# Transformer layer with edge-biased attention over each graph node's edges

A Trainium2 kernel in raw Bass, and a series of changes to it. Each change is traced through the code, then its result is given.

The first phase normalizes and projects the rows of x to queries, keys and values, orders the edges with one-hot matmuls and scatters them as records in blocks of GROUP = 8 slots. The second phase walks tiles of 128 rows and, inside a tile, groups of 8 slots, whose keys and values are gathered into a ring of three buffers in `region_a`. For each group the vector engine multiplies keys by queries, the tensor engine sums half of the products through `scT_ps` and `sc_ps` in `bank[0]`, and the vector engine sums the other half, adds the bias and keeps a running maximum. The scalar engine takes exponentials, it and the vector engine weight the values, and the tensor engine sums them; the output projection, second norm and feed-forward of earlier tiles run in between. Each engine has its own queue, and counted semaphores with the registers `groups` and `now` order them.

## The inputs

The reference program's inputs, by name, type and shape:

~~~text
x: float32 [4096, 512]
src: int32 [131072]
dst: int32 [131072]
edge_attr_8: float32 [131072, 8]
L0_gnn_Wq: float32 [512, 512]
L0_gnn_bq: float32 [512]
L0_gnn_Wk: float32 [512, 512]
L0_gnn_bk: float32 [512]
L0_gnn_Wv: float32 [512, 512]
L0_gnn_bv: float32 [512]
L0_gnn_Wo: float32 [512, 512]
L0_gnn_bo: float32 [512]
L0_gnn_ln1_g: float32 [512]
L0_gnn_ln1_b: float32 [512]
L0_gnn_ln2_g: float32 [512]
L0_gnn_ln2_b: float32 [512]
L0_gnn_W1: float32 [512, 1024]
L0_gnn_b1: float32 [1024]
L0_gnn_W2: float32 [1024, 512]
L0_gnn_b2: float32 [512]
~~~

## The kernel

This version passes the check below. Parts that the changes do not touch are left out, as marked.

~~~python
from contextlib import ExitStack
import concourse.bass as bass
from concourse import mybir
F32 = mybir.dt.float32
BF16 = mybir.dt.bfloat16
I32 = mybir.dt.int32
I16 = mybir.dt.int16
ALU = mybir.AluOpType
ACT = mybir.ActivationFunctionType
AX = mybir.AxisListType
P = 128
HEADS = 8
GROUP = 8
SUB = GROUP // 2
STREAMS = 8
SIDE = STREAMS // 2
REC = 12
LO = 64
EPS = 1e-5
PAIRS = GROUP // 2
PEEL = 5
RING = 3
FRONT = PEEL * GROUP
PAD_BIAS = -3.0e38
FLOOR = -1.0e38
TINY = 1.0e-30
HBUF = 4
RESET_AT = 240
SEED = float(0x5F3759DF - (1 << 31))
WHOLE = 12582912.0
NO_COL = 1 << 20
def layer_kernel(nc, x, src, dst, edge_bias, Wq, bq, Wk, bk, Wv, bv, Wo, bo, ln1_g, ln1_b,
                 ln2_g, ln2_b, W1, b1, W2, b2, out):
    L, C = x.shape
    E = src.shape[0]
    HID = W1.shape[1]
    D = C // HEADS
    NT = L // P
    KT = C // P
    HT = HID // P
    HI = L // LO
    COLS = E // P
    STEPS = COLS // STREAMS
    SPI = STEPS // NT
    TB = COLS // P
    RPP = L // P
    NAREA = (E // GROUP + 6 * L) // PEEL
    NBLK = NAREA * PEEL
    SH = SUB * HEADS
    FOLD = P // SH
    PADN = 80
    SCALE = float(D) ** -0.5
# ... lines 53 to 56 left out
    srcT = nc.dram_tensor("srcT", [COLS, P], I16, kind="Internal").ap()
    hiT = nc.dram_tensor("hiT", [COLS, P], I16, kind="Internal").ap()
    records = nc.dram_tensor("records", [NBLK * GROUP, REC], F32, kind="Internal").ap()
    row_info = nc.dram_tensor("row_info", [L, 4], F32, kind="Internal").ap()
    row_key = nc.dram_tensor("row_key", [L], F32, kind="Internal").ap()
    bias_rows = nc.dram_tensor("bias_rows", [3, 3 * C], BF16, kind="Internal").ap()
    q_rows = nc.dram_tensor("q_rows", [L, C], F32, kind="Internal").ap()
    x_rows = nc.dram_tensor("x_rows", [L, 2 * C], F32, kind="Internal").ap()
    kv = nc.dram_tensor("kv", [L, 2 * C], F32, kind="Internal").ap()
    blocks = records.rearrange("(n g) r -> n (g r)", g=GROUP)
    areas = records.rearrange("(n g) r -> n (g r)", g=FRONT)
    with ExitStack() as ctx:
        def sb(name, shape, dt=F32):
            return ctx.enter_context(nc.sbuf_tensor(name, shape, dt))
        def sem(name):
            return ctx.enter_context(nc.semaphore(name))
        HALF = GROUP * 2 * C
        region_a = sb("region_a", [P, RING * HALF])
        KV = [region_a[:, r * HALF:(r + 1) * HALF].rearrange("p (s c) -> p s c", s=GROUP) for r in range(RING)]
        pos_a = [0]
        def early(words):
            v = region_a[:, pos_a[0]:pos_a[0] + words]
            pos_a[0] += words
            return v
# ... lines 81 to 97 left out
        REGION_C = 17536
        region_c = sb("region_c", [P, REGION_C])
        pos_c = [0]
        def part(words):
            v = region_c[:, pos_c[0]:pos_c[0] + words]
            pos_c[0] += words
            return v
# ... lines 105 to 137 left out
        rec_all = part(4 * FRONT * REC).rearrange("p (s r) -> p s r", r=REC)
        x_w = part(2 * C)
        turned_in, turned_out = part(C), part(C)
        att, z2n = turned_in, turned_in
        attT, z2T = turned_out, part(C)
        s_all, z2 = part(2 * C), part(C)
        hT = part(HID)
        prods = part(GROUP * C).rearrange("p (s c) -> p s c", s=GROUP)
        vw = part(GROUP * C).rearrange("p (s c) -> p s c", s=GROUP)
        scT_sb, vT_sb = part(P), part(C)
        assert max(used_sort, pos_c[0]) <= REGION_C
        pos_i = [sb(f"pos_i{i}", [P, STREAMS], I32) for i in range(2)]
        part_i = sb("part_i", [P, 1], I32)
        part_f = sb("part_f", [P, 1])
        side_i = sb("side_i", [P, 1], I32)
        side_f = sb("side_f", [P, 1])
        ones_bf = sb("ones_bf", [3, P], BF16)
        ident = sb("ident", [P, P])
        fold = sb("fold", [P, SH])
        quarter_f = sb("quarter_f", [P, 1])
        quarter_i = sb("quarter_i", [P, 1], I32)
        eps_t = sb("eps_t", [P, 1])
        offs = sb("offs", [HI, 1])
        ng_f = sb("ng_f", [NT, 1])
        ng_i = sb("ng_i", [NT, 1], I32)
        counts = sb("counts", [1, NT + 1], I32)[:, :]
        ln1_cols = sb("ln1_cols", [P, 2, KT])
        ln2_cols = sb("ln2_cols", [P, 2, KT])
        b1_col = sb("b1_col", [P, HT])
        b1_half = sb("b1_half", [P, HT])
# ... lines 168 to 182 left out
        out_idx = sb("out_idx", [P, 1], I32)
        sc = sb("sc", [P, GROUP + 1, HEADS])
        pr = sb("pr", [P, GROUP + 2, HEADS])
        m_run = sb("m_run", [P, HEADS])
        l_run = sb("l_run", [P, HEADS])
        l_inv = sb("l_inv", [P, HEADS])
        singles = [ctx.enter_context(nc.psum_tensor(f"bank{i}", [P, 512], F32)) for i in range(4)]
        wide_ps = [ctx.enter_context(nc.psum_tensor(f"wide{b}", [P, 2, 512], F32)) for b in range(2)]
        bank = [singles[0], wide_ps[1][:, 0, :], singles[1], singles[2], singles[3], wide_ps[0][:, 0, :], wide_ps[0][:, 1, :], wide_ps[1][:, 1, :]]
        hist_ps = bank[3][0:HI, :]
        count_ps = bank[0][:, 0:SIDE * LO]
        turn_ps = bank[2]
        rows_ps = bank[0][:, SIDE * LO:SIDE * LO + NT * 4]
        qkv_ps = [bank[3], bank[4], bank[3]]
        scT_ps, sc_ps = bank[0][:, 0:P], bank[0][:, P:P + SH]
        vT_ps, acc_ps = bank[1], bank[7]
        wo_ps, q_ps = turn_ps, bank[3]
        h_ps = bank[5:7]
        y_ps, pv_ps = h_ps[0], bank[4][:, 0:(GROUP - 4) * HEADS].rearrange("p (s h) -> p s h", h=HEADS)
        names = """kv00 kv01 kv02 kv03 kv10 kv11 kv12 kv13 kv20 kv21 kv22 kv23 more_loaded rec_loaded src_loaded edges_loaded weights_loaded consts_a pad_ready
            table_cleared bias_cut bias_out bias_in hist_in hist_turned keys_ready turned turned_sb turned_out onehots_free onehots_ready hist_done prefix_in
            prefix_out info_ready info_out keys_loaded srcb0 srcb1 srcb_used hit_ready g_done sel_free oh1_ready
            counted1 table_ready pos_ready rec_ready scat0 scat1 x_loaded stats1 std1 z1_ready z1_turned z1_sb x_out
            qkv_done qkv_sb qkv_out place_ready placed rows_ready ng_turned ng_ready ng_out phase1_dve phase1_act
            phase1_pe weights2 q_loaded xb_ready xb_loaded cols_ready cols_free row_ready prods_ready scT_ready
            scT_sb_ready sc_summed sc_ready p_ready v_pair0 v_pair1 v_pair2 v_pair3 summed0 summed1 summed2 summed3 landed0 landed1 landed2 landed3 vT_sb_ready acc_ready acc_taken
            att_ready att_turned
            att_sb wo_done z2_ready z2_turned z2_sb h_done0 h_done1 h_act0 h_act1 h_ready0 h_ready1 y_done y_taken out_ready out_sent consts_c
            s_ready quiet restarted pool_held dve_held sp_held""".split()
        S = {n: sem(n) for n in names}
        SRCB = [S["srcb0"], S["srcb1"]]
        SCAT = [S["scat0"], S["scat1"]]
        DMA_COUNTS = [S[f"kv{r}{pair}"] for r in range(RING) for pair in range(PAIRS)] + [S["more_loaded"]]
        H_ACT, H_READY = [S["h_act0"], S["h_act1"]], [S["h_ready0"], S["h_ready1"]]
        H_DONE = [S["h_done0"], S["h_done1"]]
        LANDED = [S[f"landed{pair}"] for pair in range(PAIRS)]
        V_READY = [S[f"v_pair{pair}"] for pair in range(PAIRS)]
        SUMMED = [S[f"summed{pair}"] for pair in range(PAIRS)]
        KVS = [[S[f"kv{h}{pair}"] for pair in range(PAIRS)] for h in range(RING)]
        block = ctx.enter_context(nc.Block())
        def load_count(eng, t):
            return eng.value_load(counts[0:1, bass.ds(t, 1)], min_val=3, max_val=NBLK)
        def count_after(eng, t):
            return load_count(eng, eng.snap(nc.s_assert_within(t + 1, 1, NT, skip_runtime_bounds_check_because="t is a tile")))
        def tiles(eng):
            if eng.engine == mybir.EngineType.PE:
                return nc.Fori(0, NT, engines=[eng.engine], hint_back_edge=True)
            return nc.Fori(0, NT, engines=[eng.engine], head_slot={eng.engine: 0})
        def further(eng, n, body):
            with eng.If(n > 3):
                with nc.Fori(3, n, engines=[eng.engine], head_slot={eng.engine: 0} if eng.engine == mybir.EngineType.PE else None) as i:
                    body(i)
            eng.nop()
        @block.sync
        def _(sp):
# ... lines 238 to 256 left out
            for to, of in ((srcT, qx_row), (hiT, kv_row)):
                sp.dma_start(to.rearrange("(b c) e -> c b e", c=P),
                             of.bitcast(I16)[:, 0:COLS].rearrange("p (b e) -> p b e", b=TB)).then_inc(S["turned_out"], 16)
            sp.wait_ge(S["info_ready"], 1)
            sp.dma_start(row_info.rearrange("(h l) w -> h (l w)", h=HI),
# ... lines 262 to 276 left out
            def load_chunks(st, b):
                sp.wait_ge(S["srcb_used"], st + 1)
                sp.dma_start(srcb[b], chunk[bass.ds(st, 1), :].broadcast_to([P, STREAMS * P])).then_inc(SRCB[b], 16)
                for side in range(2):
                    of = slice(side * SIDE * P, (side + 1) * SIDE * P)
                    sp.dma_start(hib[b][side * HI:(side + 1) * HI, :], chunk_hi[bass.ds(st, 1), of].broadcast_to([HI, SIDE * P])).then_inc(SRCB[b], 16)
            sp.dma_start(x_in, x[0:P, :]).then_inc(S["x_loaded"], 16)
            for b in range(2):
                load_chunks(b, b)
            with tiles(sp) as it:
                sp.wait_ge(S["xb_ready"], it + 1)
                sp.dma_start(x_rows[bass.ts(it, P), :], xb_row).then_inc(S["x_out"], 16)
                for j in range(2, SPI):
# ... lines 290 to 301 left out
            with nc.allow_non_contiguous_dma(reason="one word a tile"):
                sp.wait_ge(S["ng_ready"], 1)
                sp.dma_start(counts[0:1, 0:NT], ng_i[:, :]).then_inc(S["ng_out"], 16)
            sp.wait_ge(S["phase1_pe"], 1)
            sp.wait_ge(S["phase1_dve"], 1)
            sp.dma_start(Wo_sb, Wo.rearrange("(k p) n -> p k n", p=P)).then_inc(S["weights2"], 16)
            sp.dma_start(W1_sb, W1.rearrange("(k p) n -> p k n", p=P)).then_inc(S["weights2"], 16)
            sp.dma_start(W2_sb, W2.rearrange("(k p) n -> p k n", p=P)).then_inc(S["weights2"], 16)
            sp.wait_ge(S["ng_out"], 16)
            ring, since, need, n_resets, count, coming = (
# ... lines 312 to 315 left out
            def arrived(r):
# ... lines 317 to 326 left out
                for pair in range(PAIRS):
                    sp.wait_ge(KVS[r][pair], sp.snap(need))
                    sp.sem_inc(LANDED[pair], 1)
                sp.sem_inc(S["cols_free"], 1)
# ... lines 331 to 345 left out
        def _(pool):
            def hold(semaphore, value):
                pool.wait_ge(semaphore, value)
                pool.sem_inc(S["pool_held"], 1)
# ... lines 350 to 373 left out
            pool.wait_ge(S["ng_out"], 16)
            pool.wait_ge(S["phase1_pe"], 1)
            pool.wait_ge(S["rows_ready"], 1)
            names = "groups now ring side off page_left late pages since n_resets n_late n_row n_sent n_x count ahead left".split()
# ... lines 378 to 381 left out
            pool.reg_mov(now, 1)
            def take_rows(to, of):
                pool.tensor_copy(to, of).then_inc(S["row_ready"], 1)
                pool.reg_add(n_row, n_row, 1)
                hold(S["row_ready"], pool.snap(n_row))
            def load_tile(u):
                pool.indirect_dma_start(rec_all[:, u * FRONT:(u + 1) * FRONT, :].rearrange("p s r -> p (s r)"), None, areas,
                                        bass.IndirectOffsetOnAxis(ap=row_w[:, 1:2].bitcast(I32), axis=0)).then_inc(S["rec_loaded"], 16)
                pool.indirect_dma_start(row_q[:, u * C:(u + 1) * C], None, q_rows,
                                        bass.IndirectOffsetOnAxis(ap=row_w[:, 0:1].bitcast(I32), axis=0)).then_inc(S["q_loaded"], 16)
            def load_x(u):
                take_rows(row_x[:, :], tile_row(u)[:, 0:1])
                pool.indirect_dma_start(x_w, None, x_rows, bass.IndirectOffsetOnAxis(ap=row_x[:, 0:1], axis=0)).then_inc(S["xb_loaded"], 16)
            def send(u):
                pool.indirect_dma_start(out, bass.IndirectOffsetOnAxis(ap=out_idx[:, 0:1], axis=0), s_all[:, u * C:(u + 1) * C], None).then_inc(S["out_sent"], 16)
            def tile_row(u):
                return row_all[:, u, :].rearrange("p a w -> p (a w)").bitcast(I32)
            def late_page(t):
                take_rows(row_l[:, :].bitcast(I32), tile_row(bass.ds(t, 1)))
                with pool.If(pool.snap(pages) > 0):
                    pool.tensor_scalar(page[:, :], page[:, :], 1.0, None, ALU.add).then_inc(S["row_ready"], 1)
                with pool.Else():
                    pool.memset(page[:, :], 1.0).then_inc(S["row_ready"], 1)
                pool.reg_add(pages, pages, 1)
                pool.reg_add(n_row, n_row, 1)
                hold(S["row_ready"], pool.snap(n_row))
                pool.tensor_scalar(past[:, :], row_l[:, 2:3], page[:, 0:1], float(NAREA - 1), ALU.is_le, ALU.mult).then_inc(S["row_ready"], 1)
                pool.reg_add(n_row, n_row, 1)
                hold(S["row_ready"], pool.snap(n_row))
                pool.tensor_scalar(area_i[:, :], row_l[:, 1:2].bitcast(I32), page[:, 0:1], past[:, 0:1], ALU.add, ALU.max).then_inc(S["row_ready"], 1)
                pool.reg_add(n_row, n_row, 1)
                hold(S["row_ready"], pool.snap(n_row))
                pool.reg_add(n_late, n_late, 1)
                def load(at):
                    pool.indirect_dma_start(rec_all[:, at * FRONT:(at + 1) * FRONT, :].rearrange("p s r -> p (s r)"), None, areas,
                                            bass.IndirectOffsetOnAxis(ap=area_i[:, 0:1], axis=0)).then_inc(S["more_loaded"], 16)
# ... lines 418 to 425 left out
            def reset():
                with pool.If(pool.snap(since) >= RESET_AT):
                    pool.reg_add(n_resets, n_resets, 1)
                    hold(S["quiet"], pool.snap(n_resets))
                    pool.drain()
                    pool.dma_reset(range(DMA_COUNTS[0].num, DMA_COUNTS[-1].num + 1))
                    pool.sem_clear(range(DMA_COUNTS[0].num, DMA_COUNTS[-1].num + 1))
                    pool.reg_mov(n_late, 0)
                    pool.reg_mov(since, 0)
                    pool.drain().then_inc(S["restarted"], 1)
                pool.reg_add(since, since, 1)
            def take_cols(r, of):
                pool.tensor_copy(cols[r][:, :], rec_all[:, bass.ds(pool.snap(of, min_val=0, max_val=4 * FRONT - GROUP), GROUP), HEADS].bitcast(I32)
                                 ).then_inc(S["cols_ready"], 1)
            def gathers(r):
                if r == 0:
# ... lines 442 to 460 left out
            def tail_rows(t):
                with pool.If(t > 3):
                    pool.reg_add(n_sent, n_sent, 1)
                    hold(S["out_ready"], pool.snap(n_sent))
                    with pool.If(pool.snap(side) > 0):
                        send(1)
                    with pool.Else():
                        send(0)
                pool.nop()
            def tail_input(t):
                with pool.If(t > 1):
                    pool.reg_add(n_x, n_x, 1)
                    hold(S["s_ready"], pool.snap(n_x))
                    load_x(bass.ds(pool.snap(nc.s_assert_within(t - 2, 0, NT - 3, skip_runtime_bounds_check_because="the If has t > 1")), 1))
                pool.nop()
# ... lines 476 to 529 left out
        def _(act):
# ... lines 531 to 540 left out
            with tiles(act) as it:
                def table(j):
                    st = it * SPI + j
                    act.wait_ge(S["counted1"], st + 1)
                    act.wait_ge(S["g_done"], st)
                    act.copy(table_sb, count_ps).then_inc(S["table_ready"], 1)
                def fill(j):
                    st = it * SPI + j
                    act.wait_ge(SCAT[j % 2], (it * (SPI // 2) + j // 2) * 16 * STREAMS)
                    act.copy(rec_w[j % 2][:, :, 0:HEADS],
                             edge_sb[:, bass.ds(st * (STREAMS * HEADS), STREAMS * HEADS)].rearrange("p (s h) -> p s h", s=STREAMS)
                             )
                    act.copy(rec_w[j % 2][:, :, HEADS:HEADS + 1].rearrange("p s o -> p (s o)").bitcast(I32),
                             dst_i[:, bass.ds(st * STREAMS, STREAMS)]).then_inc(S["rec_ready"], 1)
                act.wait_ge(S["stats1"], it + 1)
                act.activation(std[:, :], mv[:, 1:2], ACT.Sqrt, bias=eps_t[:, :]).then_inc(S["std1"], 1)
                table(0)
                fill(0)
# ... lines 559 to 564 left out
                def keep(w):
                    act.wait_ge(S["qkv_done"], it * 3 + w + 1)
                    act.activation(rows[w], qkv_ps[w][:, :], ACT.Copy, scale=SCALE if w == 0 else 1.0).then_inc(S["qkv_sb"], 1)
                for j in range(1, SPI):
                    table(j)
# ... lines 570 to 589 left out
            def take_scT():
                act.wait_ge(S["scT_ready"], now)
                act.wait_ge(S["sc_summed"], groups)
                act.copy(scT_sb, scT_ps).then_inc(S["scT_sb_ready"], 1)
            def take_vT():
                act.wait_ge(SUMMED[3], now)
                act.wait_ge(S["acc_ready"], groups)
                act.copy(vT_sb, vT_ps[:, :]).then_inc(S["vT_sb_ready"], 1)
            def exponents():
                act.wait_ge(S["sc_ready"], now)
                act.activation(pv_ps, sc[:, 3:GROUP - 1, :], ACT.Exp)
                act.activation(pr[:, 0:GROUP + 1, :], sc[:, :, :], ACT.Exp).then_inc(S["p_ready"], 1)
                act.drain()
            def weigh(pair, reg, freed, t=None, first=False):
                v_part = region_a[:, bass.ds(act.snap(reg, min_val=0, max_val=(RING - 1) * HALF), HALF)].rearrange("p (s c) -> p s c", s=GROUP)
                act.wait_ge(SUMMED[pair], freed)
                for s in (2 * pair, 2 * pair + 1):
                    if s == 1:
                        if first:
                            with act.If(t > 0):
                                take_vT()
                        else:
                            take_vT()
                    for hd in range(HEADS):
                        of = slice(hd * D, (hd + 1) * D)
                        last = act.activation(vw[:, s, of], v_part[:, s, C + hd * D:C + (hd + 1) * D], ACT.Copy, scale=pr[:, s + 1, hd:hd + 1])
                last.then_inc(V_READY[pair], 1)
            def turn_att(k):
                act.wait_ge(S["att_turned"], k)
                act.copy(attT, turn_ps[:, :]).then_inc(S["att_sb"], 1)
            def turn_z2(k):
                act.wait_ge(S["z2_turned"], k + 1)
                for c in range(KT):
                    last = act.activation(z2T[:, c * P:(c + 1) * P], turn_ps[:, c * P:(c + 1) * P], ACT.Identity,
                                          bias=ln2_cols[:, 1, c:c + 1], scale=ln2_cols[:, 0, c:c + 1])
                last.then_inc(S["z2_sb"], 1)
            def hidden(k, a):
                if a == 0:
                    act.wait_ge(S["y_done"], k)
                act.wait_ge(H_DONE[a], k)
                for c in range(HT // 2):
                    ps = h_ps[a][:, c * P:(c + 1) * P]
                    half_b = b1_half[:, a * HT // 2 + c:a * HT // 2 + c + 1]
                    act.activation(hT[:, a * HID // 2 + c * P:a * HID // 2 + (c + 1) * P], ps, ACT.Identity, bias=half_b, scale=0.5)
                    last = act.activation(ps, ps, ACT.Tanh, bias=half_b, scale=0.5)
                last.then_inc(H_ACT[a], 1)
# ... lines 636 to 682 left out
        def _(dve):
            def hold(semaphore, value):
                dve.wait_ge(semaphore, value)
                dve.sem_inc(S["dve_held"], 1)
            dve.wait_ge(S["consts_a"], 3)
            dve.tensor_copy(iota_f[:, :], iota_i[:, :])
            dve.tensor_copy(part_f[:, :], part_i[:, :])
            dve.tensor_copy(rid_f[:, :], rid_i[:, :])
# ... lines 691 to 694 left out
            dve.drain()
            dve.tensor_scalar(quarter_i[:, :], part_i[:, :], FOLD.bit_length() - 1, None, ALU.arith_shift_right)
            dve.drain()
            dve.tensor_copy(quarter_f[:, :], quarter_i[:, :])
            dve.tensor_scalar(side_i[:, :], part_i[:, :], HI - 1, None, ALU.bitwise_and)
            dve.drain()
            dve.tensor_copy(side_f[:, :], side_i[:, :])
            dve.tensor_scalar(shifted[:, :], iota_f[:, :], -float(HI), part_f[:, 0:1], ALU.add, ALU.is_equal)
            dve.tensor_scalar(fold[:, :], iota_f[:, 0:SH], quarter_f[:, 0:1], None, ALU.is_equal)
            dve.tensor_scalar(ident[:, :], iota_f[:, :], part_f[:, 0:1], None, ALU.is_equal)
            dve.tensor_scalar(tri[:, :], iota_f[:, :], part_f[:, 0:1], None, ALU.is_lt)
            dve.tensor_scalar(triT[:, :], iota_f[:, :], part_f[:, 0:1], None, ALU.is_gt)
            dve.wait_ge(S["src_loaded"], 16)
            dve.tensor_copy(src_f, int_a)
            dve.tensor_scalar(int_b, int_a, LO.bit_length() - 1, None, ALU.arith_shift_right)
            dve.drain()
            dve.tensor_copy(hi_f, int_b)
            dve.tensor_copy(hi_b, int_b)
            dve.drain()
            dve.tensor_scalar(int_b, int_a, LO - 1, None, ALU.bitwise_and)
            dve.drain()
            dve.tensor_copy(lo_b, int_b)
            dve.tensor_copy(bins[:, :, :], iota_f[:, 0:LO].unsqueeze(2).broadcast_to([P, LO, STREAMS]))
            dve.drain()
            dve.drain().then_inc(S["keys_ready"], 1)
            def one_hots(b, c0):
                dve.tensor_tensor(hi_oh[b][:, :, :], hi_b[:, bass.ds(c0, STREAMS)].unsqueeze(1).broadcast_to([P, HI, STREAMS]),
                                  bins[:, 0:HI, :], ALU.is_equal)
                return dve.tensor_tensor(lo_oh[b][:, :, :], lo_b[:, bass.ds(c0, STREAMS)].unsqueeze(1).broadcast_to([P, LO, STREAMS]),
                                         bins[:, :, :], ALU.is_equal)
# ... lines 725 to 782 left out
            def hits(b, n):
                dve.wait_ge(SRCB[b], n * 48)
                dve.tensor_scalar(hitT[b], hib[b], side_f[:, 0:1], None, ALU.is_equal).then_inc(S["hit_ready"], 1)
            hits(0, 1)
            with tiles(dve) as it:
# ... lines 788 to 817 left out
                dve.tensor_tensor(xb_row[:, 0:C], x_in, bo_all, ALU.add)
                dve.tensor_tensor(xb_row[:, C:2 * C], x_in, b2_all, ALU.add).then_inc(S["xb_ready"], 1)
                step(0)
                dve.wait_ge(S["std1"], it + 1)
# ... lines 822 to 836 left out
                dve.scalar_tensor_tensor(tile_info[:, :, :], iota_f[:, 0:NT].unsqueeze(2).broadcast_to([P, NT, 4]), rank_t,
                                         info_sb[:, bass.ds(it, 1), :].broadcast_to([P, NT, 4]), ALU.is_equal, ALU.mult).then_inc(S["place_ready"], 1)
                for j in range(2, SPI):
                    step(j)
# ... lines 841 to 857 left out
            for r in (groups, at, was, off, front, late, q_at, older, oldest, sent):
                dve.reg_mov(r, 0)
            dve.reg_mov(now, 1)
            for sem_of in ("v_pair1", "v_pair2"):
                dve.sem_inc(S[sem_of], RING)
            dve.sem_inc(S["s_ready"], 1)
            dve.sem_inc(S["acc_taken"], 2)
            def slots(reg):
                return region_a[:, bass.ds(dve.snap(reg, min_val=0, max_val=(RING - 1) * HALF), HALF)].rearrange("p (s c) -> p s c", s=GROUP)
            def heads(ap):
                return ap.rearrange("p (h d) -> p h d", h=HEADS)
            def products():
                kv_in = slots(at)
                dve.wait_ge(S["scT_ready"], groups)
                for pair in range(PAIRS):
                    of = slice(2 * pair, 2 * pair + 2)
                    dve.wait_ge(LANDED[pair], now)
                    last = dve.tensor_tensor(prods[:, of, :], kv_in[:, of, 0:C],
                                             q_ps[:, :].unsqueeze(1).broadcast_to([P, 2, C]), ALU.mult)
                    if pair == 1:
                        last.then_inc(S["prods_ready"], 1)
            def weigh():
                kv_in = slots(was)
                dve.wait_ge(S["p_ready"], groups)
                for s in range(2, GROUP - 2, 2):
                    dve.wait_ge(SUMMED[s // 2], groups)
                    dve.tensor_tensor(vw[:, s:s + 2, :].rearrange("p s (h d) -> p s h d", h=HEADS),
                                      kv_in[:, s:s + 2, C:2 * C].rearrange("p s (h d) -> p s h d", h=HEADS),
                                      pv_ps[:, s - 2:s, :].unsqueeze(3).broadcast_to([P, 2, HEADS, D]),
                                      ALU.mult).then_inc(V_READY[s // 2], 1)
            def scale():
                dve.wait_ge(S["acc_ready"], groups)
                dve.tensor_tensor(heads(acc_ps[:, :]), heads(acc_ps[:, :]), pr[:, 0, :].unsqueeze(2).broadcast_to([P, HEADS, D]),
                                  ALU.mult).then_inc(S["acc_taken"], 1)
            def add_weights():
                dve.tensor_tensor(pr[:, GROUP + 1, :], l_run[:, :], pr[:, 0, :], ALU.mult)
                dve.drain()
                dve.tensor_reduce(l_run[:, :], pr[:, 1:GROUP + 2, :].rearrange("p s h -> p h s"), AX.X, ALU.add)
            def first_weights():
                dve.tensor_reduce(l_run[:, :], pr[:, 1:GROUP + 1, :].rearrange("p s h -> p h s"), AX.X, ALU.add)
            def finish(k):
                dve.tensor_scalar(l_inv[:, :], l_run[:, :], TINY, None, ALU.max)
                dve.drain()
                dve.reciprocal(l_inv[:, :], l_inv[:, :])
                dve.drain()
                dve.wait_ge(S["z2_turned"], k)
                dve.wait_ge(S["acc_ready"], groups)
                dve.tensor_tensor(heads(att), heads(acc_ps[:, :]), l_inv[:, :].unsqueeze(2).broadcast_to([P, HEADS, D]), ALU.mult).then_inc(S["att_ready"], 1)
                dve.drain().then_inc(S["acc_taken"], 1)
            def softmax(bias):
                far = sc[:, SUB + 1:, :]
                dve.tensor_reduce(far, prods[:, SUB:, :].rearrange("p s (h d) -> p s h d", h=HEADS), AX.X, ALU.add)
                dve.drain()
                dve.tensor_tensor(far, far, bias[:, SUB:, :], ALU.add)
                dve.wait_ge(S["sc_summed"], groups)
                dve.tensor_tensor(sc[:, 1:SUB + 1, :], sc_ps.rearrange("p (s h) -> p s h", s=SUB), bias[:, 0:SUB, :], ALU.add)
                dve.drain()
                dve.tensor_reduce(m_run[:, :], sc[:, :, :].rearrange("p s h -> p h s"), AX.X, ALU.max)
                dve.drain()
                dve.tensor_tensor(sc[:, :, :], sc[:, :, :], m_run[:, :].unsqueeze(1).broadcast_to([P, GROUP + 1, HEADS]),
                                  ALU.subtract).then_inc(S["sc_ready"], 1)
                dve.drain()
            def silu(k, a):
                of = slice(a * HID // 2, (a + 1) * HID // 2)
                dve.wait_ge(H_ACT[a], k)
                dve.scalar_tensor_tensor(hT[:, of], h_ps[a][:, :], 1.0, hT[:, of], ALU.add, ALU.mult).then_inc(H_READY[a], 1)
            def summed(reg):
                return s_all[:, bass.ds(dve.snap(reg, min_val=0, max_val=C), C)]
            def take_y(k, s_w):
                dve.wait_ge(S["y_done"], k + 1)
                dve.tensor_tensor(s_w, s_w, y_ps[:, :], ALU.add).then_inc(S["y_taken"], 1)
                dve.drain()
            def last_norm(u, s_w):
                dve.bn_stats(stats[:, :], s_w)
                dve.drain()
                dve.bn_aggr(mv[:, 2:4], stats[:, :])
                dve.drain()
                inverse_root(1)
                dve.tensor_copy(out_idx[:, :], row_all[:, u, 0].bitcast(I32))
                dve.tensor_scalar(s_w, s_w, mv[:, 2:3], rstd[:, 1:2], ALU.subtract, ALU.mult)
                dve.drain().then_inc(S["out_ready"], 1)
            def inverse_root(of):
                dve.tensor_scalar(var_w[:, :], mv[:, 2 * of + 1:2 * of + 2], EPS, None, ALU.add)
                dve.drain()
# ... lines 942 to 950 left out
            def middle(k):
                dve.wait_ge(S["xb_loaded"], k * 16)
                dve.wait_ge(S["wo_done"], k)
                dve.tensor_tensor(z2, wo_ps[:, :], x_w[:, 0:C], ALU.add)
                dve.drain()
                dve.bn_stats(stats[:, :], z2)
                dve.drain()
                dve.bn_aggr(mv[:, 0:2], stats[:, :])
                dve.drain()
                inverse_root(0)
                dve.tensor_scalar(z2n, z2, mv[:, 0:1], rstd[:, 0:1], ALU.subtract, ALU.mult).then_inc(S["z2_ready"], 1)
            def residual(s_w):
                dve.tensor_tensor(s_w, z2, x_w[:, C:2 * C], ALU.add).then_inc(S["s_ready"], 1)
                dve.drain()
            def body(t, stage):
                if stage == 0:
                    hold(S["q_loaded"], t * 16 + 16)
                    dve.tensor_copy(q_ps[:, :], row_q[:, bass.ds(dve.snap(q_at, min_val=0, max_val=C), C)])
                    dve.drain()
                products()
                if stage == 0:
                    with dve.If(t > 0):
                        weigh()
                        scale()
                        add_weights()
                        dve.drain()
                    with dve.If(t > 2):
                        dve.reg_add(oldest, oldest, 1)
                        silu(dve.snap(oldest), 1)
                    dve.memset(sc[:, 0, :], FLOOR)
                    dve.drain()
                else:
                    weigh()
                    dve.tensor_copy(sc[:, 0, :], m_run[:, :])
                if stage == 1:
                    with dve.If(t > 2):
                        take_y(dve.snap(oldest), summed(dve.snap(dve.snap(q_at) * -1 + C)))
                    with dve.If(t > 0):
                        finish(t)
                    first_weights()
# ... lines 991 to 1049 left out
            def half(u):
                return s_all[:, (u % 2) * C:(u % 2 + 1) * C]
# ... lines 1052 to 1072 left out
        def _(pe):
# ... lines 1074 to 1083 left out
            def count(b):
                for s in range(SIDE):
                    for side in range(2):
                        last = pe.matmul(count_ps[side * HI:(side + 1) * HI, s * LO:(s + 1) * LO], hi_oh[b][:, :, side * SIDE + s],
                                         lo_oh[b][:, :, side * SIDE + s], start=False, stop=True, skip_group_check=True)
                return last
# ... lines 1090 to 1100 left out
            pe.wait_ge(S["prefix_in"], 1)
            pe.matmul(turn_ps[0:HI, 0:1], triT[0:HI, 0:HI], offs[:, :], start=True, stop=True).then_inc(S["prefix_out"], 1)
            pe.wait_ge(S["info_ready"], 1)
            pe.matmul(bank[0][:, 0:SIDE * LO + NT * 4], zeros_bf[:, 0:P], zeros_bf[:, 0:SIDE * LO + NT * 4], start=True, stop=True)
# ... lines 1105 to 1111 left out
            with tiles(pe) as it:
                def place():
                    pe.wait_ge(S["place_ready"], it + 1)
                    pe.matmul(rows_ps, place_oh, tile_info[:, :, :].rearrange("p t w -> p (t w)"), start=False, stop=True,
                              skip_group_check=True).then_inc(S["placed"], 1)
                def step(j):
                    st = it * SPI + j
# ... lines 1119 to 1132 left out
                def project(w):
                    pe.wait_ge(S["qkv_sb"], it * 3 + w // 2)
                    pe.matmul(qkv_ps[w][:, :], ones_bf[:, :], bias_bf[:, w * C:(w + 1) * C], start=True, stop=False)
                    for c in range(KT):
                        last = pe.matmul(qkv_ps[w][:, :], zT1[:, c * P:(c + 1) * P], Wqkv[:, w, c, :],
                                         start=False, stop=c == KT - 1)
                    last.then_inc(S["qkv_done"], 1)
# ... lines 1140 to 1152 left out
            pe.wait_ge(S["z1_sb"], NT)
            pe.transpose(turn_ps[0:NT, 0:P], widest, ident[:, :]).then_inc(S["ng_turned"], 1)
            pe.wait_ge(S["qkv_done"], 3 * NT)
            pe.sem_inc(S["phase1_pe"], 1)
            pe.wait_ge(S["qkv_sb"], 3 * NT)
            pe.wait_ge(S["sel_free"], STEPS + 1)
            pe.wait_ge(S["ng_out"], 16)
            groups, now, ahead, count, coming, older, oldest = (pe.alloc_register(f"pe_{n}") for n in ("groups", "now", "ahead", "count", "coming", "older", "oldest"))
            pe.reg_mov(older, 0)
            pe.reg_mov(oldest, 0)
            pe.reg_mov(groups, 0)
            pe.reg_mov(now, 1)
            pe.reg_mov(ahead, RING)
            for sem_of in ("y_taken", "y_done", "z2_turned", "acc_ready", "summed0", "summed1", "summed2", "summed3"):
                pe.sem_inc(S[sem_of], 1)
            prod_cols = prods[:, 0:SUB, :].rearrange("p s (h j i) -> p i (s h) j", h=HEADS, j=FOLD)
            def sum_d():
                pe.wait_ge(S["scT_sb_ready"], groups)
                pe.wait_ge(S["sc_ready"], groups)
                pe.wait_ge(S["prods_ready"], now)
                for i in range(D // FOLD):
                    last = pe.matmul(scT_ps, prod_cols[:, i, :], ident[:, :], start=i == 0, stop=i == D // FOLD - 1, is_transpose=True)
                last.then_inc(S["scT_ready"], 1)
            def turn_scores():
                pe.wait_ge(S["scT_sb_ready"], now)
                pe.matmul(sc_ps, scT_sb, fold[:, :], start=True, stop=True).then_inc(S["sc_summed"], 1)
            def sum_v(pair):
                if pair == 0:
                    pe.wait_ge(S["vT_sb_ready"], groups)
                pe.wait_ge(V_READY[pair], ahead)
                for s in (2 * pair, 2 * pair + 1):
                    for c in range(KT):
                        last = pe.matmul(vT_ps[:, c * P:(c + 1) * P], vw[:, s, c * P:(c + 1) * P], ident[:, :],
                                         start=s == 0 and c == 0, stop=s == GROUP - 1, is_transpose=True,
                                         skip_group_check=True)
                last.then_inc(SUMMED[pair], 1)
            def turn_sum(first=False):
                pe.wait_ge(S["vT_sb_ready"], groups)
                pe.wait_ge(S["acc_taken"], groups)
                for c in range(KT):
                    last = pe.matmul(acc_ps[:, c * P:(c + 1) * P], vT_sb[:, c * P:(c + 1) * P], ident[:, :],
                                     start=first and c == 0, stop=c == KT - 1, is_transpose=True, skip_group_check=True)
                last.then_inc(S["acc_ready"], 1)
            def turn_att(k):
                pe.wait_ge(S["att_ready"], k)
                for c in range(KT):
                    last = pe.transpose(turn_ps[:, c * P:(c + 1) * P], att[:, c * P:(c + 1) * P], ident[:, :])
                last.then_inc(S["att_turned"], 1)
            def out_proj(k):
                pe.wait_ge(S["weights2"], 48)
                pe.wait_ge(S["att_sb"], k)
                for c in range(KT):
                    last = pe.matmul(wo_ps[:, :], attT[:, c * P:(c + 1) * P], Wo_sb[:, c, :], start=c == 0, stop=c == KT - 1)
                last.then_inc(S["wo_done"], 1)
            def turn_z2(k):
                pe.wait_ge(S["z2_ready"], k)
                for c in range(KT):
                    last = pe.transpose(turn_ps[:, c * P:(c + 1) * P], z2n[:, c * P:(c + 1) * P], ident[:, :])
                last.then_inc(S["z2_turned"], 1)
            def up(k, a):
                if a == 0:
                    pe.wait_ge(S["z2_sb"], k)
                    pe.wait_ge(S["y_taken"], k)
                for m in range(a * HT // 2, (a + 1) * HT // 2):
                    for c in range(KT):
                        last = pe.matmul(h_ps[m // 4][:, (m % 4) * P:(m % 4 + 1) * P], W1_sb[:, c, m * P:(m + 1) * P],
                                         z2T[:, c * P:(c + 1) * P], start=c == 0, stop=c == KT - 1)
                last.then_inc(H_DONE[a], 1)
            def down(k, a):
                pe.wait_ge(H_READY[a], k)
                for m in range(a * HT // 2, (a + 1) * HT // 2):
                    last = pe.matmul(y_ps[:, :], hT[:, m * P:(m + 1) * P], W2_sb[:, m, :], start=m == 0, stop=m == HT - 1)
                if a == 1:
                    last.then_inc(S["y_done"], 1)
            def body(t, stage):
                if stage == 1:
                    with pe.If(t > 1):
                        pe.reg_add(older, older, 1)
                        turn_z2(pe.snap(older))
                    pe.nop()
                sum_d()
                if stage == 0:
                    with pe.If(t > 0):
                        turn_sum()
                    turn_scores()
                    with pe.If(t > 0):
                        sum_v(0)
                        sum_v(1)
                        sum_v(2)
                        sum_v(3)
                        with pe.If(t > 2):
                            pe.reg_add(oldest, oldest, 1)
                            down(pe.snap(oldest), 0)
                    with pe.If(t > 2):
                        down(pe.snap(oldest), 1)
                    pe.nop()
                else:
                    if stage == 1:
                        with pe.If(t > 0):
                            turn_sum()
                    else:
                        turn_sum(stage == 2)
                    turn_scores()
                    sum_v(0)
                    sum_v(1)
                    if stage == 2:
                        pe.reg_mov(coming, count_after(pe, t))
                    sum_v(2)
                    sum_v(3)
                if stage == 1:
                    with pe.If(t > 1):
                        up(pe.snap(older), 0)
# ... lines 1265 to 1301 left out
_INS = ["x", "src", "dst", "edge_attr_8"] + ["L0_gnn_" + n for n in (
    "Wq", "bq", "Wk", "bk", "Wv", "bv", "Wo", "bo", "ln1_g", "ln1_b", "ln2_g", "ln2_b", "W1", "b1", "W2", "b2")]
def kernel(**inputs):
# ... lines 1305 to 1310 left out
    for name in _INS:
        a = _np.ascontiguousarray(inputs[name])
        arrays[f"in_{name}_dram"] = a
        args.append(nc.dram_tensor(f"in_{name}_dram", a.shape, _mybir.dt.from_np(a.dtype), kind="ExternalInput").ap())
    shape = inputs["x"].shape
    args.append(nc.dram_tensor("out_0_dram", shape, _mybir.dt.float32, kind="ExternalOutput").ap())
# ... lines 1317 to 1320 left out
~~~

## The check

Each version is built for the chip and then run in the instruction-level simulator with its race detector on. The run must end, and the outputs must be finite and agree with the reference within bounds. A version can fail by a data race (a PSUM bank conflict among them), a semaphore race, a deadlock, NaN or inf, wrong values, a read of memory that it has not written, or a refusal by the build. The simulator fills memory that was never written with NaN and refuses most reads of bytes that still belong to an earlier tile.

## Change 1, to the kernel above

~~~diff
--- before.py
+++ after.py
@@ -194,7 +194,7 @@
         turn_ps = bank[2]
         rows_ps = bank[0][:, SIDE * LO:SIDE * LO + NT * 4]
         qkv_ps = [bank[3], bank[4], bank[3]]
-        scT_ps, sc_ps = bank[0][:, 0:P], bank[0][:, P:P + SH]
+        scT_ps, sc_ps = bank[0][:, 0:P], bank[0][:, P:P + 2 * SH]
         vT_ps, acc_ps = bank[1], bank[7]
         wo_ps, q_ps = turn_ps, bank[3]
         h_ps = bank[5:7]
@@ -905,12 +905,10 @@
                 dve.tensor_tensor(heads(att), heads(acc_ps[:, :]), l_inv[:, :].unsqueeze(2).broadcast_to([P, HEADS, D]), ALU.mult).then_inc(S["att_ready"], 1)
                 dve.drain().then_inc(S["acc_taken"], 1)
             def softmax(bias):
-                far = sc[:, SUB + 1:, :]
-                dve.tensor_reduce(far, prods[:, SUB:, :].rearrange("p s (h d) -> p s h d", h=HEADS), AX.X, ALU.add)
-                dve.drain()
-                dve.tensor_tensor(far, far, bias[:, SUB:, :], ALU.add)
+                dve.tensor_reduce(sc_ps[:, SH:], prods[:, SUB:, :].rearrange("p s (h d) -> p (s h) d", h=HEADS), AX.X, ALU.add)
+                dve.drain()
                 dve.wait_ge(S["sc_summed"], groups)
-                dve.tensor_tensor(sc[:, 1:SUB + 1, :], sc_ps.rearrange("p (s h) -> p s h", s=SUB), bias[:, 0:SUB, :], ALU.add)
+                dve.tensor_tensor(sc[:, 1:GROUP + 1, :], sc_ps.rearrange("p (s h) -> p s h", s=GROUP), bias, ALU.add)
                 dve.drain()
                 dve.tensor_reduce(m_run[:, :], sc[:, :, :].rearrange("p s h -> p h s"), AX.X, ALU.max)
                 dve.drain()
@@ -1175,7 +1173,7 @@
                 last.then_inc(S["scT_ready"], 1)
             def turn_scores():
                 pe.wait_ge(S["scT_sb_ready"], now)
-                pe.matmul(sc_ps, scT_sb, fold[:, :], start=True, stop=True).then_inc(S["sc_summed"], 1)
+                pe.matmul(sc_ps[:, 0:SH], scT_sb, fold[:, :], start=True, stop=True).then_inc(S["sc_summed"], 1)
             def sum_v(pair):
                 if pair == 0:
                     pe.wait_ge(S["vT_sb_ready"], groups)
~~~

The change widens `sc_ps` to 2 * SH columns, has `softmax` reduce the far half of `prods` into its upper columns, and adds the bias in one instruction over all GROUP slots. Two things are to be checked: whether the reduction into `sc_ps[:, SH:]` never overlaps another engine's access to `bank[0]`, and whether `sc_ps` holds all GROUP slots in `bias` order when read.

With C = 512, the width of `q_ps`, D // FOLD is 64 // 4 = 16. `products` posts `prods_ready` at `pair == 1`, so the tensor engine may run the 16 transposes of `sum_d` into `scT_ps` while the vector engine goes on with pairs 2 and 3. `take_scT` then reads `scT_ps`, and `turn_scores` writes `sc_ps[:, 0:SH]`. All of this is `bank[0]` on 128 partitions, and so is the new reduction into `sc_ps[:, SH:]`.

The matmul of `turn_scores` posts only `sc_summed`, and `softmax` waits for `sc_summed` below the reduction; the drain between them empties only the vector engine. The Trainium skill, page "PSUM — Partial Sum Buffer", states that two engines on one bank and quadrant collide even at disjoint columns.

The slot order is right: 2 * SH = 64 columns are 8 slots of 8 heads, `fold` filling slots 0 to 3 and the reduction slots 4 to 7. The write to `sc_ps[:, SH:]` still races the matmul's write to `bank[0]`.

Verdict: it fails with a data race.

Result: the version failed with a data race.

~~~text
PsumBankConflict: PSUM bank conflict (core 0): DVE WRITE(bank0) and the earlier PE WRITE(bank0) both use PSUM bank 0, partitions 0-31, and nothing orders them: the earlier instruction is PE instruction #3753 and engine DVE is only synchronized with PE instructions through #3736. Two engines may not access one 2048-byte PSUM bank within the same 32-partition quadrant at the same time, reads included and whether or not their bytes overlap (here partitions 0-127 on PE and 0-127 on DVE): the bank is one single-ported RAM per partition and the hardware does not arbitrate. On trn2 the NEFF runs to completion and NRT reports TRAINIUM_NC_ERROR_TYPE_PSUM_COLLISION (NRT_EXEC_COMPLETED_WITH_ERR, code 1004), a colliding read can return corrupted data and a colliding Activation or DVE write is mostly dropped; measured for every pairing of a PE write, an Activation read or write and a DVE read or write in one block, clean across quadrants and across banks. Order the two with a semaphore wait, or put them on different banks. (neuron-cc's scheduler fences such pairs, in a pass concourse does not run; Tile serializes the accesses to each PSUM bank.)
[cut]
~~~

## Change 2, to the kernel above

~~~diff
--- before.py
+++ after.py
@@ -144,7 +144,7 @@
         hT = part(HID)
         prods = part(GROUP * C).rearrange("p (s c) -> p s c", s=GROUP)
         vw = part(GROUP * C).rearrange("p (s c) -> p s c", s=GROUP)
-        scT_sb, vT_sb = part(P), part(C)
+        scT_sb, vT_sb = part(2 * P), part(C)
         assert max(used_sort, pos_c[0]) <= REGION_C
         pos_i = [sb(f"pos_i{i}", [P, STREAMS], I32) for i in range(2)]
         part_i = sb("part_i", [P, 1], I32)
@@ -194,7 +194,7 @@
         turn_ps = bank[2]
         rows_ps = bank[0][:, SIDE * LO:SIDE * LO + NT * 4]
         qkv_ps = [bank[3], bank[4], bank[3]]
-        scT_ps, sc_ps = bank[0][:, 0:P], bank[0][:, P:P + SH]
+        scT_ps, sc_ps = bank[0][:, 0:2 * P], bank[0][:, 2 * P:2 * P + 2 * SH]
         vT_ps, acc_ps = bank[1], bank[7]
         wo_ps, q_ps = turn_ps, bank[3]
         h_ps = bank[5:7]
@@ -204,7 +204,7 @@
             prefix_out info_ready info_out keys_loaded srcb0 srcb1 srcb_used hit_ready g_done sel_free oh1_ready
             counted1 table_ready pos_ready rec_ready scat0 scat1 x_loaded stats1 std1 z1_ready z1_turned z1_sb x_out
             qkv_done qkv_sb qkv_out place_ready placed rows_ready ng_turned ng_ready ng_out phase1_dve phase1_act
-            phase1_pe weights2 q_loaded xb_ready xb_loaded cols_ready cols_free row_ready prods_ready scT_ready
+            phase1_pe weights2 q_loaded xb_ready xb_loaded cols_ready cols_free row_ready prods_a prods_b scT_ready
             scT_sb_ready sc_summed sc_ready p_ready v_pair0 v_pair1 v_pair2 v_pair3 summed0 summed1 summed2 summed3 landed0 landed1 landed2 landed3 vT_sb_ready acc_ready acc_taken
             att_ready att_turned
             att_sb wo_done z2_ready z2_turned z2_sb h_done0 h_done1 h_act0 h_act1 h_ready0 h_ready1 y_done y_taken out_ready out_sent consts_c
@@ -218,6 +218,7 @@
         LANDED = [S[f"landed{pair}"] for pair in range(PAIRS)]
         V_READY = [S[f"v_pair{pair}"] for pair in range(PAIRS)]
         SUMMED = [S[f"summed{pair}"] for pair in range(PAIRS)]
+        PRODS = [S["prods_a"], S["prods_b"]]
         KVS = [[S[f"kv{h}{pair}"] for pair in range(PAIRS)] for h in range(RING)]
         block = ctx.enter_context(nc.Block())
         def load_count(eng, t):
@@ -874,8 +875,8 @@
                     dve.wait_ge(LANDED[pair], now)
                     last = dve.tensor_tensor(prods[:, of, :], kv_in[:, of, 0:C],
                                              q_ps[:, :].unsqueeze(1).broadcast_to([P, 2, C]), ALU.mult)
-                    if pair == 1:
-                        last.then_inc(S["prods_ready"], 1)
+                    if pair % 2:
+                        last.then_inc(PRODS[pair // 2], 1)
             def weigh():
                 kv_in = slots(was)
                 dve.wait_ge(S["p_ready"], groups)
@@ -905,12 +906,8 @@
                 dve.tensor_tensor(heads(att), heads(acc_ps[:, :]), l_inv[:, :].unsqueeze(2).broadcast_to([P, HEADS, D]), ALU.mult).then_inc(S["att_ready"], 1)
                 dve.drain().then_inc(S["acc_taken"], 1)
             def softmax(bias):
-                far = sc[:, SUB + 1:, :]
-                dve.tensor_reduce(far, prods[:, SUB:, :].rearrange("p s (h d) -> p s h d", h=HEADS), AX.X, ALU.add)
-                dve.drain()
-                dve.tensor_tensor(far, far, bias[:, SUB:, :], ALU.add)
                 dve.wait_ge(S["sc_summed"], groups)
-                dve.tensor_tensor(sc[:, 1:SUB + 1, :], sc_ps.rearrange("p (s h) -> p s h", s=SUB), bias[:, 0:SUB, :], ALU.add)
+                dve.tensor_tensor(sc[:, 1:GROUP + 1, :], sc_ps.rearrange("p (s h) -> p s h", s=GROUP), bias, ALU.add)
                 dve.drain()
                 dve.tensor_reduce(m_run[:, :], sc[:, :, :].rearrange("p s h -> p h s"), AX.X, ALU.max)
                 dve.drain()
@@ -978,7 +975,6 @@
                         dve.reg_add(oldest, oldest, 1)
                         silu(dve.snap(oldest), 1)
                     dve.memset(sc[:, 0, :], FLOOR)
-                    dve.drain()
                 else:
                     weigh()
                     dve.tensor_copy(sc[:, 0, :], m_run[:, :])
@@ -1165,17 +1161,22 @@
             pe.reg_mov(ahead, RING)
             for sem_of in ("y_taken", "y_done", "z2_turned", "acc_ready", "summed0", "summed1", "summed2", "summed3"):
                 pe.sem_inc(S[sem_of], 1)
-            prod_cols = prods[:, 0:SUB, :].rearrange("p s (h j i) -> p i (s h) j", h=HEADS, j=FOLD)
-            def sum_d():
-                pe.wait_ge(S["scT_sb_ready"], groups)
-                pe.wait_ge(S["sc_ready"], groups)
-                pe.wait_ge(S["prods_ready"], now)
+            prod_cols = prods.rearrange("p s (h j i) -> p i (s h) j", h=HEADS, j=FOLD)
+            def sum_d(a):
+                if a == 0:
+                    pe.wait_ge(S["scT_sb_ready"], groups)
+                    pe.wait_ge(S["sc_ready"], groups)
+                pe.wait_ge(PRODS[a], now)
                 for i in range(D // FOLD):
-                    last = pe.matmul(scT_ps, prod_cols[:, i, :], ident[:, :], start=i == 0, stop=i == D // FOLD - 1, is_transpose=True)
-                last.then_inc(S["scT_ready"], 1)
+                    last = pe.matmul(scT_ps[:, a * P:(a + 1) * P], prod_cols[:, i, a * SH:(a + 1) * SH], ident[:, :],
+                                     start=i == 0, stop=i == D // FOLD - 1, is_transpose=True)
+                if a == 1:
+                    last.then_inc(S["scT_ready"], 1)
             def turn_scores():
                 pe.wait_ge(S["scT_sb_ready"], now)
-                pe.matmul(sc_ps, scT_sb, fold[:, :], start=True, stop=True).then_inc(S["sc_summed"], 1)
+                for a in range(2):
+                    last = pe.matmul(sc_ps[:, a * SH:(a + 1) * SH], scT_sb[:, a * P:(a + 1) * P], fold[:, :], start=True, stop=True)
+                last.then_inc(S["sc_summed"], 1)
             def sum_v(pair):
                 if pair == 0:
                     pe.wait_ge(S["vT_sb_ready"], groups)
@@ -1230,10 +1231,11 @@
                         pe.reg_add(older, older, 1)
                         turn_z2(pe.snap(older))
                     pe.nop()
-                sum_d()
+                sum_d(0)
                 if stage == 0:
                     with pe.If(t > 0):
                         turn_sum()
+                    sum_d(1)
                     turn_scores()
                     with pe.If(t > 0):
                         sum_v(0)
@@ -1252,6 +1254,7 @@
                             turn_sum()
                     else:
                         turn_sum(stage == 2)
+                    sum_d(1)
                     turn_scores()
                     sum_v(0)
                     sum_v(1)
~~~

The change sums both halves of `prods` on the tensor engine, with `sum_d(1)` after `turn_sum`, and drops the far reduction and the drain after the FLOOR memset. Two things are to be checked: whether nothing that `turn_sum` waits for depends on the `scT_ready` that `sum_d(1)` posts, and whether the memset of `sc[:, 0, :]` lands before the `m_run` reduction reads it.

`turn_sum` waits for `vT_sb_ready` and `acc_taken` at `groups`; the products and scores of its own group count to `now`, one more. `SUMMED[3]` starts at 1 and gains nothing in the first group, so `take_vT` in group n waits for `sum_v(3)` of group n, which stands behind `turn_sum`. `scale` and `finish` wait for `acc_ready`, which `turn_sum` posts. Both counts therefore come from earlier groups. `prods_b` comes from `products`, which waits for `scT_ready` only at `groups`. No circle closes through `sum_d(1)`.

After the memset, `softmax` adds the bias into `sc[:, 1:GROUP + 1, :]`, drains, and only then reduces into `m_run`, so that drain covers `sc[:, 0, :]`. The dropped drain guards no read of `prods` in `softmax`, since the far reduction is gone.

The tensor engine reads all 8 slots after `prods_a` and `prods_b`, and `scT_ready` follows the last of 32 transposes. `bank[0]` holds 256 + 64 = 320 of 512 columns, and `softmax` touches it only after `sc_summed`.

Verdict: it passes the check.

Result: the version passed the check.

## Change 3, on top of change 2

~~~diff
--- before.py
+++ after.py
@@ -154,7 +154,9 @@
         ones_bf = sb("ones_bf", [3, P], BF16)
         ident = sb("ident", [P, P])
         fold = sb("fold", [P, SH])
+        fold_far = sb("fold_far", [P, SH // 2])
         quarter_f = sb("quarter_f", [P, 1])
+        eighth_f = sb("eighth_f", [P, 1])
         quarter_i = sb("quarter_i", [P, 1], I32)
         eps_t = sb("eps_t", [P, 1])
         offs = sb("offs", [HI, 1])
@@ -702,6 +704,11 @@
             dve.tensor_copy(side_f[:, :], side_i[:, :])
             dve.tensor_scalar(shifted[:, :], iota_f[:, :], -float(HI), part_f[:, 0:1], ALU.add, ALU.is_equal)
             dve.tensor_scalar(fold[:, :], iota_f[:, 0:SH], quarter_f[:, 0:1], None, ALU.is_equal)
+            dve.tensor_scalar(quarter_i[:, :], quarter_i[:, :], 1, None, ALU.arith_shift_right)
+            dve.drain()
+            dve.tensor_copy(eighth_f[:, :], quarter_i[:, :])
+            dve.drain()
+            dve.tensor_scalar(fold_far[:, :], iota_f[:, 0:SH // 2], eighth_f[:, 0:1], None, ALU.is_equal)
             dve.tensor_scalar(ident[:, :], iota_f[:, :], part_f[:, 0:1], None, ALU.is_equal)
             dve.tensor_scalar(tri[:, :], iota_f[:, :], part_f[:, 0:1], None, ALU.is_lt)
             dve.tensor_scalar(triT[:, :], iota_f[:, :], part_f[:, 0:1], None, ALU.is_gt)
@@ -875,8 +882,8 @@
                     dve.wait_ge(LANDED[pair], now)
                     last = dve.tensor_tensor(prods[:, of, :], kv_in[:, of, 0:C],
                                              q_ps[:, :].unsqueeze(1).broadcast_to([P, 2, C]), ALU.mult)
-                    if pair % 2:
-                        last.then_inc(PRODS[pair // 2], 1)
+                    if pair in (1, 2):
+                        last.then_inc(PRODS[pair - 1], 1)
             def weigh():
                 kv_in = slots(was)
                 dve.wait_ge(S["p_ready"], groups)
@@ -906,6 +913,8 @@
                 dve.tensor_tensor(heads(att), heads(acc_ps[:, :]), l_inv[:, :].unsqueeze(2).broadcast_to([P, HEADS, D]), ALU.mult).then_inc(S["att_ready"], 1)
                 dve.drain().then_inc(S["acc_taken"], 1)
             def softmax(bias):
+                dve.tensor_reduce(sc_ps[:, SH + SH // 2:], prods[:, GROUP - 2:, :].rearrange("p s (h d) -> p (s h) d", h=HEADS), AX.X, ALU.add)
+                dve.drain()
                 dve.wait_ge(S["sc_summed"], groups)
                 dve.tensor_tensor(sc[:, 1:GROUP + 1, :], sc_ps.rearrange("p (s h) -> p s h", s=GROUP), bias, ALU.add)
                 dve.drain()
@@ -975,6 +984,7 @@
                         dve.reg_add(oldest, oldest, 1)
                         silu(dve.snap(oldest), 1)
                     dve.memset(sc[:, 0, :], FLOOR)
+                    dve.drain()
                 else:
                     weigh()
                     dve.tensor_copy(sc[:, 0, :], m_run[:, :])
@@ -1161,22 +1171,24 @@
             pe.reg_mov(ahead, RING)
             for sem_of in ("y_taken", "y_done", "z2_turned", "acc_ready", "summed0", "summed1", "summed2", "summed3"):
                 pe.sem_inc(S[sem_of], 1)
-            prod_cols = prods.rearrange("p s (h j i) -> p i (s h) j", h=HEADS, j=FOLD)
+            prod_cols = prods[:, 0:SUB, :].rearrange("p s (h j i) -> p i (s h) j", h=HEADS, j=FOLD)
+            prod_far = prods[:, SUB:SUB + 2, :].rearrange("p s (h j i) -> p i (s h) j", h=HEADS, j=2 * FOLD)
             def sum_d(a):
                 if a == 0:
                     pe.wait_ge(S["scT_sb_ready"], groups)
                     pe.wait_ge(S["sc_ready"], groups)
                 pe.wait_ge(PRODS[a], now)
-                for i in range(D // FOLD):
-                    last = pe.matmul(scT_ps[:, a * P:(a + 1) * P], prod_cols[:, i, a * SH:(a + 1) * SH], ident[:, :],
-                                     start=i == 0, stop=i == D // FOLD - 1, is_transpose=True)
+                parts = D // FOLD // (a + 1)
+                for i in range(parts):
+                    of = prod_far[:, i] if a else prod_cols[:, i]
+                    last = pe.matmul(scT_ps[:, a * P:(a + 1) * P], of, ident[:, :],
+                                     start=i == 0, stop=i == parts - 1, is_transpose=True)
                 if a == 1:
                     last.then_inc(S["scT_ready"], 1)
             def turn_scores():
                 pe.wait_ge(S["scT_sb_ready"], now)
-                for a in range(2):
-                    last = pe.matmul(sc_ps[:, a * SH:(a + 1) * SH], scT_sb[:, a * P:(a + 1) * P], fold[:, :], start=True, stop=True)
-                last.then_inc(S["sc_summed"], 1)
+                pe.matmul(sc_ps[:, 0:SH], scT_sb[:, 0:P], fold[:, :], start=True, stop=True)
+                pe.matmul(sc_ps[:, SH:SH + SH // 2], scT_sb[:, P:2 * P], fold_far[:, :], start=True, stop=True).then_inc(S["sc_summed"], 1)
             def sum_v(pair):
                 if pair == 0:
                     pe.wait_ge(S["vT_sb_ready"], groups)
~~~

The change leaves six slots' sums to the tensor engine, using `fold_far` for two, and has `softmax` reduce the last two slots into the end of `sc_ps`. Two things are to be checked: whether `prod_far` and `fold_far` agree on which rows form each score, and whether the reduction into `sc_ps` never overlaps another engine's access to `bank[0]`.

`prod_far` takes slots 4 and 5 and splits D = 64 into 8 values of j, 2 * FOLD, and 8 of i. `(s h) j` gives 2 * 8 * 8 = 128 rows, and `parts` is 16 // 2 = 8. `quarter_i` is the partition shifted right by 2 and then by 1, so column c of `fold_far` picks rows 8c to 8c + 7, the eight j of one slot and head. The two agree, and 16 sums land at `sc_ps[:, SH:SH + SH // 2]`.

`products` posts `prods_b` from pair 2, so the tensor engine may finish `sum_d(1)` and go on to `turn_scores` while the vector engine is still ahead of its wait. The second matmul there posts `sc_summed`. `softmax` opens with a reduction into `sc_ps[:, SH + SH // 2:]`, and its wait for `sc_summed` comes after that and a drain of its own engine.

Both writes are in `bank[0]` on all partitions. By the Trainium skill, page "PSUM — Partial Sum Buffer", separate columns do not keep two engines apart, so the reduction races the `fold_far` matmul.

Verdict: it fails with a data race.

Result: the version failed with a data race.

~~~text
PsumBankConflict: PSUM bank conflict (core 0): DVE WRITE(bank0) and the earlier PE WRITE(bank0) both use PSUM bank 0, partitions 0-31, and nothing orders them: the earlier instruction is PE instruction #3762 and engine DVE is only synchronized with PE instructions through #3736. Two engines may not access one 2048-byte PSUM bank within the same 32-partition quadrant at the same time, reads included and whether or not their bytes overlap (here partitions 0-127 on PE and 0-127 on DVE): the bank is one single-ported RAM per partition and the hardware does not arbitrate. On trn2 the NEFF runs to completion and NRT reports TRAINIUM_NC_ERROR_TYPE_PSUM_COLLISION (NRT_EXEC_COMPLETED_WITH_ERR, code 1004), a colliding read can return corrupted data and a colliding Activation or DVE write is mostly dropped; measured for every pairing of a PE write, an Activation read or write and a DVE read or write in one block, clean across quadrants and across banks. Order the two with a semaphore wait, or put them on different banks. (neuron-cc's scheduler fences such pairs, in a pass concourse does not run; Tile serializes the accesses to each PSUM bank.)
[cut]
~~~

## Change 4, on top of change 2

~~~diff
--- before.py
+++ after.py
@@ -154,7 +154,9 @@
         ones_bf = sb("ones_bf", [3, P], BF16)
         ident = sb("ident", [P, P])
         fold = sb("fold", [P, SH])
+        fold_far = sb("fold_far", [P, SH // 2])
         quarter_f = sb("quarter_f", [P, 1])
+        eighth_f = sb("eighth_f", [P, 1])
         quarter_i = sb("quarter_i", [P, 1], I32)
         eps_t = sb("eps_t", [P, 1])
         offs = sb("offs", [HI, 1])
@@ -194,7 +196,7 @@
         turn_ps = bank[2]
         rows_ps = bank[0][:, SIDE * LO:SIDE * LO + NT * 4]
         qkv_ps = [bank[3], bank[4], bank[3]]
-        scT_ps, sc_ps = bank[0][:, 0:2 * P], bank[0][:, 2 * P:2 * P + 2 * SH]
+        scT_ps, sc_ps = bank[0][:, 0:2 * P], bank[0][:, 2 * P:2 * P + 3 * SH // 2]
         vT_ps, acc_ps = bank[1], bank[7]
         wo_ps, q_ps = turn_ps, bank[3]
         h_ps = bank[5:7]
@@ -702,6 +704,11 @@
             dve.tensor_copy(side_f[:, :], side_i[:, :])
             dve.tensor_scalar(shifted[:, :], iota_f[:, :], -float(HI), part_f[:, 0:1], ALU.add, ALU.is_equal)
             dve.tensor_scalar(fold[:, :], iota_f[:, 0:SH], quarter_f[:, 0:1], None, ALU.is_equal)
+            dve.tensor_scalar(quarter_i[:, :], quarter_i[:, :], 1, None, ALU.arith_shift_right)
+            dve.drain()
+            dve.tensor_copy(eighth_f[:, :], quarter_i[:, :])
+            dve.drain()
+            dve.tensor_scalar(fold_far[:, :], iota_f[:, 0:SH // 2], eighth_f[:, 0:1], None, ALU.is_equal)
             dve.tensor_scalar(ident[:, :], iota_f[:, :], part_f[:, 0:1], None, ALU.is_equal)
             dve.tensor_scalar(tri[:, :], iota_f[:, :], part_f[:, 0:1], None, ALU.is_lt)
             dve.tensor_scalar(triT[:, :], iota_f[:, :], part_f[:, 0:1], None, ALU.is_gt)
@@ -906,8 +913,12 @@
                 dve.tensor_tensor(heads(att), heads(acc_ps[:, :]), l_inv[:, :].unsqueeze(2).broadcast_to([P, HEADS, D]), ALU.mult).then_inc(S["att_ready"], 1)
                 dve.drain().then_inc(S["acc_taken"], 1)
             def softmax(bias):
+                far = sc[:, GROUP - 1:, :]
+                dve.tensor_reduce(far, prods[:, GROUP - 2:, :].rearrange("p s (h d) -> p s h d", h=HEADS), AX.X, ALU.add)
+                dve.drain()
+                dve.tensor_tensor(far, far, bias[:, GROUP - 2:, :], ALU.add)
                 dve.wait_ge(S["sc_summed"], groups)
-                dve.tensor_tensor(sc[:, 1:GROUP + 1, :], sc_ps.rearrange("p (s h) -> p s h", s=GROUP), bias, ALU.add)
+                dve.tensor_tensor(sc[:, 1:GROUP - 1, :], sc_ps.rearrange("p (s h) -> p s h", s=GROUP - 2), bias[:, 0:GROUP - 2, :], ALU.add)
                 dve.drain()
                 dve.tensor_reduce(m_run[:, :], sc[:, :, :].rearrange("p s h -> p h s"), AX.X, ALU.max)
                 dve.drain()
@@ -975,6 +986,7 @@
                         dve.reg_add(oldest, oldest, 1)
                         silu(dve.snap(oldest), 1)
                     dve.memset(sc[:, 0, :], FLOOR)
+                    dve.drain()
                 else:
                     weigh()
                     dve.tensor_copy(sc[:, 0, :], m_run[:, :])
@@ -1161,22 +1173,24 @@
             pe.reg_mov(ahead, RING)
             for sem_of in ("y_taken", "y_done", "z2_turned", "acc_ready", "summed0", "summed1", "summed2", "summed3"):
                 pe.sem_inc(S[sem_of], 1)
-            prod_cols = prods.rearrange("p s (h j i) -> p i (s h) j", h=HEADS, j=FOLD)
+            prod_cols = prods[:, 0:SUB, :].rearrange("p s (h j i) -> p i (s h) j", h=HEADS, j=FOLD)
+            prod_far = prods[:, SUB:SUB + 2, :].rearrange("p s (h j i) -> p i (s h) j", h=HEADS, j=2 * FOLD)
             def sum_d(a):
                 if a == 0:
                     pe.wait_ge(S["scT_sb_ready"], groups)
                     pe.wait_ge(S["sc_ready"], groups)
                 pe.wait_ge(PRODS[a], now)
-                for i in range(D // FOLD):
-                    last = pe.matmul(scT_ps[:, a * P:(a + 1) * P], prod_cols[:, i, a * SH:(a + 1) * SH], ident[:, :],
-                                     start=i == 0, stop=i == D // FOLD - 1, is_transpose=True)
+                parts = D // FOLD // (a + 1)
+                for i in range(parts):
+                    of = prod_far[:, i] if a else prod_cols[:, i]
+                    last = pe.matmul(scT_ps[:, a * P:(a + 1) * P], of, ident[:, :],
+                                     start=i == 0, stop=i == parts - 1, is_transpose=True)
                 if a == 1:
                     last.then_inc(S["scT_ready"], 1)
             def turn_scores():
                 pe.wait_ge(S["scT_sb_ready"], now)
-                for a in range(2):
-                    last = pe.matmul(sc_ps[:, a * SH:(a + 1) * SH], scT_sb[:, a * P:(a + 1) * P], fold[:, :], start=True, stop=True)
-                last.then_inc(S["sc_summed"], 1)
+                pe.matmul(sc_ps[:, 0:SH], scT_sb[:, 0:P], fold[:, :], start=True, stop=True)
+                pe.matmul(sc_ps[:, SH:SH + SH // 2], scT_sb[:, P:2 * P], fold_far[:, :], start=True, stop=True).then_inc(S["sc_summed"], 1)
             def sum_v(pair):
                 if pair == 0:
                     pe.wait_ge(S["vT_sb_ready"], groups)
~~~

The change leaves six slots' sums to the tensor engine, using `fold_far` for two, and has `softmax` reduce the last two slots into `sc` and add their bias there. Two things are to be checked: whether `far` and the `sc_ps` sum together fill every slot of `sc` before the `m_run` reduction, and whether `fold_far` matches the `(s h) j` order of `prod_far`.

`sc` has GROUP + 1 = 9 rows. Row 0 is the FLOOR memset or the copy of `m_run`. `far` is `sc[:, GROUP - 1:, :]`, rows 7 and 8, reduced from `prods` slots 6 and 7, drained, and given `bias[:, GROUP - 2:, :]`, the same two slots. After `sc_summed`, rows 1 to 6 take the 3 * SH // 2 = 48 columns of `sc_ps`, 6 slots of 8 heads, with `bias[:, 0:GROUP - 2, :]`. A drain follows before the reduction into `m_run`, so all nine rows are in place. `far` lies in SBUF, so `softmax` touches `bank[0]` only behind the wait.

`prod_far` covers slots 4 and 5 with j = 2 * FOLD = 8, so `(s h) j` is 2 * 8 * 8 = 128 rows, and 16 // 2 = 8 transposes cover D = 64. `fold_far` compares its column with the partition shifted right by 2 and again by 1. Column c thus sums rows 8c to 8c + 7, one slot and head, and the 16 columns land behind the 32 of `fold`.

Verdict: it passes the check.

Result: the version passed the check.

## Change 5, on top of change 4

~~~diff
--- before.py
+++ after.py
@@ -882,8 +882,8 @@
                     dve.wait_ge(LANDED[pair], now)
                     last = dve.tensor_tensor(prods[:, of, :], kv_in[:, of, 0:C],
                                              q_ps[:, :].unsqueeze(1).broadcast_to([P, 2, C]), ALU.mult)
-                    if pair % 2:
-                        last.then_inc(PRODS[pair // 2], 1)
+                    if pair in (1, 2):
+                        last.then_inc(PRODS[pair - 1], 1)
             def weigh():
                 kv_in = slots(was)
                 dve.wait_ge(S["p_ready"], groups)
~~~

The change posts `prods_b` after the third pair of products in place of the fourth. Two things are to be checked: whether `sum_d(1)` reads only slots of `prods` that are written when `prods_b` is posted, and whether the last pair's products are complete before `softmax` reduces `prods[:, GROUP - 2:, :]`.

Pair 2 writes `prods[:, 4:6, :]`, and its multiply now posts `PRODS[1]`; pair 1 still posts `PRODS[0]`, so each semaphore gains one per group. `sum_d(1)` reads `prod_far`, which is `prods[:, SUB:SUB + 2, :]`, slots 4 and 5. Those are exactly the slots of the posting instruction, and an increment on the multiply itself fires at its completion. `sum_d(0)` reads slots 0 to 3 behind `PRODS[0]`.

Slots 6 and 7 are written by pair 3 and read by the reduction in `softmax`, both on the vector engine. The Trainium skill, page "VectorE: DVE Perf Modes", states that such a read needs more than program order. At stage 0 the `dve.drain()` after the FLOOR memset separates them; at the other stages a `dve.drain()` in `body`, after `weigh` and before `softmax`, does. `prods_b` never gave that order: it goes to the tensor engine and returns through `sc_summed`, whose wait stands below the reduction. Moving the post therefore takes no order away.

The next `products` waits for `scT_ready`, posted after the last transpose has read slot 5, before it overwrites slots 0 to 5.

Verdict: it passes the check.

Result: the version passed the check.
